# A gated state-space block followed by a routed two-expert feed-forward layer

A Trainium2 kernel in raw Bass, and a series of changes to it. Each change is traced through the code, then its result is given.

The kernel walks NC chunks of 512 tokens, and `steps` gives the tensor, Vector, ScalarE and Pool programs a prologue, a `Fori` loop over pairs of chunks, one last step and an epilogue. In the step for chunk f these engines finish the output projection and expert feed-forward of f while they run the input projection, convolution, scan and gating of chunk a = f + 1 and, except in the last step, the first normalisation of chunk a + 1. Most matmul operands are split into a high and a low part, and the products accumulate in the PSUM tensors `tok` and `blk`, while `turn` takes the transposes. SP loads `x_in`, keeps the residual in the two slots of `x_mid` and stores the result from there. Ordering between engines is explicit: semaphores only count upwards, and most waits compute their count from the chunk or pair number.

## The inputs

The reference program's inputs, by name, type and shape:

~~~text
L0_attn_x: float32 [8, 1024, 256]
L0_attn_w_in: float32 [256, 1024]
L0_attn_conv_w: float32 [512, 1, 4]
L0_attn_conv_b: float32 [512]
L0_attn_w_B: float32 [512, 16]
L0_attn_w_C: float32 [16, 512]
L0_attn_w_out: float32 [512, 256]
L0_ffn_Wr: float32 [256, 8]
L0_ffn_br: float32 [8]
L0_ffn_W1: float32 [8, 256, 256]
L0_ffn_b1: float32 [8, 256]
L0_ffn_W2: float32 [8, 256, 256]
L0_ffn_b2: float32 [8, 256]
~~~

## The kernel

This version passes the check below.

~~~python
from contextlib import ExitStack
import concourse.bass as bass
from concourse import mybir
ALU = mybir.AluOpType
ACT = mybir.ActivationFunctionType
F32 = mybir.dt.float32
F32R = mybir.dt.float32r
U32 = mybir.dt.uint32
P = 128
DECAY, GAIN = 0.9, 0.1
EPS = 1e-5
TOP_K = 2
def build_block(nc, x, w_in, conv_w, conv_b, w_B, w_C, w_out, Wr, br, W1, b1, W2, b2, out):
    B, S, D = x.shape
    DI = w_out.shape[0]
    NST = w_B.shape[1]
    TAPS = conv_w.shape[2]
    E = Wr.shape[1]
    CH = 512
    PER = S // CH
    NC = B * PER
    TT = CH // P
    KD = D // P
    JD = DI // P
    JF = TOP_K * KD
    HALO = TAPS - 1
    REP = P // (2 * NST)
    assert PER == 2 and TT == 4 and KD == 2 and JD == 4 and JF == 4 and NST == 16 and E == 8
    x_t = x.rearrange("b s d -> (b s) d").rearrange("(c n p) d -> c p n d", p=P, n=TT)
    out_t = out.rearrange("b s d -> (b s) d").rearrange("(c n p) d -> c p n d", p=P, n=TT)
    with ExitStack() as ctx:
        def sb(name, shape, dt=F32):
            return ctx.enter_context(nc.sbuf_tensor(name, shape, dt))
        def sem(name):
            return ctx.enter_context(nc.semaphore(name))
        ident = sb("ident", [P, P])
        decay = sb("decay", [P, CH])
        w_in_hi, w_in_lo = sb("w_in_hi", [P, KD, 2 * DI], F32R), sb("w_in_lo", [P, KD, 2 * DI], F32R)
        w_out_hi, w_out_lo = sb("w_out_hi", [P, JD, D], F32R), sb("w_out_lo", [P, JD, D], F32R)
        b_mix = sb("b_mix", [P, JD, P], F32R)
        c_mix = sb("c_mix", [P, DI], F32R)
        wb_raw = sb("wb_raw", [P, JD, NST])
        tap_w = sb("tap_w", [P, JD, TAPS])
        tap_b = sb("tap_b", [P, JD])
        w_router = sb("w_router", [P, KD, E])
        b_router = sb("b_router", [1, E])
        w1_all, w2_all = sb("w1_all", [P, E, KD * D]), sb("w2_all", [P, E, KD * D])
        b1_all = sb("b1_all", [P, E, KD])
        b2_all = sb("b2_all", [P, E, D])
        w1_hi, w1_lo = sb("w1_hi", [P, TOP_K, KD * D], F32R), sb("w1_lo", [P, TOP_K, KD * D], F32R)
        w2_hi, w2_lo = sb("w2_hi", [P, TOP_K, KD * D], F32R), sb("w2_lo", [P, TOP_K, KD * D], F32R)
        b1_sel = sb("b1_sel", [P, TOP_K, KD])
        b2_sum, b2_sel = sb("b2_sum", [P, D]), sb("b2_sel", [P, D])
        scores = sb("scores", [1, E])
        best = sb("best", [1, 8])
        expert = sb("expert", [1, 8], U32)
        x_in = sb("x_in", [P, TT, D])
        x_mid = sb("x_mid", [P, 2, TT, D])
        normed = sb("normed", [P, TT, D])
        stats1_t, stats2_t = sb("stats1_t", [P, TT, 6]), sb("stats2_t", [P, TT, 6])
        mean_var1, mean_var2 = sb("mean_var1", [P, TT, 2]), sb("mean_var2", [P, TT, 2])
        var_eps1, var_eps2 = sb("var_eps1", [P, TT]), sb("var_eps2", [P, TT])
        rstd1, rstd2 = sb("rstd1", [P, TT]), sb("rstd2", [P, TT])
        neg_mean = sb("neg_mean", [P, TT])
        minus_half = sb("minus_half", [P, TT])
        unused = sb("unused", [1, 1])
        xn1_hi, xn1_lo = sb("xn1_hi", [P, KD, CH], F32R), sb("xn1_lo", [P, KD, CH], F32R)
        xn2_hi, xn2_lo = sb("xn2_hi", [P, KD, CH], F32R), sb("xn2_lo", [P, KD, CH], F32R)
        first_tok = sb("first_tok", [P, KD])
        conv = sb("conv", [P, JD, CH + HALO])
        xc_hi, xc_lo = sb("xc_hi", [P, JD, CH], F32R), sb("xc_lo", [P, JD, CH], F32R)
        gate = sb("gate", [P, JD, CH])
        y_hi, y_lo = sb("y_hi", [P, JD, CH], F32R), sb("y_lo", [P, JD, CH], F32R)
        state = sb("state", [P, 2, CH])
        state_mix = sb("state_mix", [P, CH], F32R)
        hid = sb("hid", [P, JF, CH])
        hid_hi, hid_lo = sb("hid_hi", [P, JF, CH], F32R), sb("hid_lo", [P, JF, CH], F32R)
        turn = [ctx.enter_context(nc.psum_tensor(f"turn{k}", [P, CH], F32)) for k in range(KD)]
        tok = [ctx.enter_context(nc.psum_tensor(f"tok{h}", [P, CH], F32)) for h in range(2)]
        blk = [ctx.enter_context(nc.psum_tensor(f"blk{j}", [P, CH], F32)) for j in range(JD)]
        win_loaded = [sem("win_loaded0"), sem("win_loaded1")]
        wout_loaded = sem("wout_loaded")
        taps_loaded = sem("taps_loaded")
        mix_loaded = sem("mix_loaded")
        late_loaded = sem("late_loaded")
        e_loaded = sem("e_loaded")
        x_loaded = sem("x_loaded")
        res_loaded = [sem("res_loaded0"), sem("res_loaded1")]
        consts_set = sem("consts_set")
        w_hi_set = sem("w_hi_set")
        w_lo_set = sem("w_lo_set")
        z_out_lo_set = sem("z_out_lo_set")
        stat1_step, stat2_step = sem("stat1_step"), sem("stat2_step")
        stats1_ready = sem("stats1_ready")
        stats2_ready = sem("stats2_ready")
        rstd1_set, rstd2_set = sem("rstd1_set"), sem("rstd2_set")
        norm1_ready = sem("norm1_ready")
        norm2_ready = sem("norm2_ready")
        turned1, turned2 = sem("turned1"), sem("turned2")
        turned_first = sem("turned_first")
        t1_hi, t1_lo = sem("t1_hi"), sem("t1_lo")
        t2_hi, t2_lo = sem("t2_hi"), sem("t2_lo")
        xp_ready = sem("xp_ready")
        tap_first = sem("tap_first")
        edge_set = sem("edge_set")
        tap_added = sem("tap_added")
        silu_set = sem("silu_set")
        xc_hi_set, xc_lo_set = sem("xc_hi_set"), sem("xc_lo_set")
        z_ready = sem("z_ready")
        gate_set = sem("gate_set")
        u_ready, scanned = sem("u_ready"), sem("scanned")
        h_hi, h_lo = sem("h_hi"), sem("h_lo")
        c_ready = sem("c_ready")
        y_set = sem("y_set")
        y_hi_set, y_lo_set = sem("y_hi_set"), sem("y_lo_set")
        mixed = sem("mixed")
        mid_set = sem("mid_set")
        b2_added = sem("b2_added")
        first_set = sem("first_set")
        scored = sem("scored")
        route_step = sem("route_step")
        w1_hi_set, w1_lo_set = sem("w1_hi_set"), sem("w1_lo_set")
        w2_hi_set, w2_lo_set = sem("w2_hi_set"), sem("w2_lo_set")
        b1_set = sem("b1_set")
        b2_set = sem("b2_set")
        up_ready = sem("up_ready")
        gelu_set = sem("gelu_set")
        g_hi = sem("g_hi")
        g_lo = sem("g_lo")
        down_ready = sem("down_ready")
        done = sem("done")
        stored = [sem("stored0"), sem("stored1")]
        passed = sem("passed")
        raw_in = gate[:].rearrange("p j c -> p (j c)").rearrange("p (k c) -> p k c", k=KD)
        raw_out = hid[:, 0:JD * D // CH, :].rearrange("p h c -> p (h c)").rearrange("p (j c) -> p j c", j=JD)
        raw_c = hid[:, JF - 1, :]
        block = ctx.enter_context(nc.Block())
        def steps(eng, prologue, step, epilogue):
            prologue()
            with eng.Fori(0, NC // 2 - 1) as i:
                step(i * 2, 0, i, True)
                step(i * 2 + 1, 1, i, True)
            step(NC - 2, 0, NC // 2 - 1, False)
            epilogue()
        @block.sync
        def _(sp):
            sp.dma_start(x_in[:], x_t[0]).then_inc(x_loaded, 16)
            z_cols = slice(DI, 2 * DI)
            sp.dma_start(raw_in[:, :, z_cols], w_in[:, z_cols].rearrange("(k p) c -> p k c", p=P)).then_inc(win_loaded[1], 16)
            sp.dma_start(raw_out, w_out.rearrange("(j p) c -> p j c", p=P)).then_inc(wout_loaded, 16)
            sp.wait_ge(norm1_ready, 1)
            sp.dma_start(x_in[:], x_t[1]).then_inc(x_loaded, 16)
            sp.dma_start(x_mid[:, 0], x_t[0]).then_inc(res_loaded[0], 16)
            sp.dma_start(x_mid[:, 1], x_t[1]).then_inc(res_loaded[1], 16)
            sp.dma_start(w_router[:], Wr.rearrange("(k p) e -> p k e", p=P)).then_inc(late_loaded, 16)
            sp.dma_start(b_router[:], br.rearrange("(o e) -> o e", o=1)).then_inc(late_loaded, 16)
            with nc.allow_non_contiguous_dma(reason="a small transposed load, once"):
                sp.dma_start(b1_all[:], b1.rearrange("e (k p) -> p e k", p=P)).then_inc(late_loaded, 16)
            sp.dma_start(w1_all[:].rearrange("p e (k d) -> p e k d", k=KD),
                         W1.rearrange("e (k p) d -> p e k d", p=P)).then_inc(e_loaded, 16)
            sp.dma_start(w2_all[:].rearrange("p e (k d) -> p e k d", k=KD),
                         W2.rearrange("e (k p) d -> p e k d", p=P)).then_inc(e_loaded, 16)
            sp.dma_start(b2_all[:], b2.rearrange("(o e) d -> o e d", o=1).broadcast_to([P, E, D])).then_inc(e_loaded, 16)
            def fetch(c):
                sp.wait_ge(norm1_ready, c)
                sp.dma_start(x_in[:], x_t[c]).then_inc(x_loaded, 16)
            def store(f, q):
                sp.wait_ge(done, f * 2 + 4)
                sp.dma_start(out_t[f], x_mid[:, q]).then_inc(stored[q], 16)
            def refill(c, q, seq):
                sp.wait_ge(stored[q], seq * 16)
                sp.dma_start(x_mid[:, q], x_t[c]).then_inc(res_loaded[q], 16)
            def step(f, q, seq, ahead):
                if ahead:
                    fetch(f + 3)
                store(f, q)
                refill(f + 2, q, seq + 1)
            fetch(2)
            with sp.Fori(0, NC // 2 - 2) as i:
                step(i * 2, 0, i, True)
                step(i * 2 + 1, 1, i, True)
            step(NC - 4, 0, NC // 2 - 2, True)
            step(NC - 3, 1, NC // 2 - 2, False)
            store(NC - 2, 0)
            store(NC - 1, 1)
            for q in range(2):
                sp.wait_ge(stored[q], 16 * (NC // 2))
        @block.gpsimd
        def _(pool):
            nc.gpsimd.memset(minus_half[:], -0.5).then_inc(consts_set, 1)
            nc.gpsimd.memset(ident[:], 0.0).then_inc(consts_set, 1)
            nc.gpsimd.memset(decay[:], DECAY).then_inc(consts_set, 1)
            pool.wait_ge(consts_set, 3)
            nc.gpsimd.affine_select(out=ident[:], in_=ident[:], compare_op=ALU.not_equal, fill=1.0, base=0,
                                    pattern=[[-1, P]], channel_multiplier=1).then_inc(consts_set, 1)
            pool.wait_ge(consts_set, 4)
            def pow1(c):
                pool.wait_ge(stats1_ready, c + 1)
                nc.gpsimd.tensor_tensor(rstd1[:], var_eps1[:], minus_half[:], ALU.pow).then_inc(rstd1_set, 1)
            def norm1(c):
                pool.wait_ge(rstd1_set, c + 1)
                pool.sem_inc(passed, 1)
                for n in range(TT):
                    ins = nc.gpsimd.tensor_scalar(normed[:, n, :], x_in[:, n, :], neg_mean[:, n:n + 1],
                                                  rstd1[:, n:n + 1], ALU.add, ALU.mult)
                ins.then_inc(norm1_ready, 1)
            def pow2(f, h):
                pool.wait_ge(stats2_ready, f * 2 + h + 1)
                n = slice(2 * h, 2 * h + 2)
                nc.gpsimd.tensor_tensor(rstd2[:, n], var_eps2[:, n], minus_half[:, n], ALU.pow).then_inc(rstd2_set, 1)
            def split_conv(a, js):
                for j in js:
                    pool.wait_ge(xc_hi_set, a * JD + j + 1)
                    nc.gpsimd.tensor_tensor(xc_lo[:, j, :], conv[:, j, 0:CH], xc_hi[:, j, :].bitcast(F32),
                                            ALU.subtract).then_inc(xc_lo_set, 1)
            def choose_w2(seq):
                pool.wait_ge(e_loaded, 48)
                pool.wait_ge(route_step, seq * 3 + 3)
                pool.sem_inc(passed, 1)
                chosen = [nc.gpsimd.value_load(expert[0:1, t:t + 1], min_val=0, max_val=E - 1) for t in range(TOP_K)]
                for t in range(TOP_K):
                    raw = w2_all[:, bass.ds(chosen[t], 1), :].rearrange("p o c -> p (o c)")
                    nc.gpsimd.tensor_copy(w2_hi[:, t, :], raw).then_inc(w2_hi_set, 1)
                    pool.wait_ge(w2_hi_set, seq * TOP_K + t + 1)
                    pool.sem_inc(passed, 1)
                    nc.gpsimd.tensor_tensor(w2_lo[:, t, :], raw, w2_hi[:, t, :].bitcast(F32),
                                            ALU.subtract).then_inc(w2_lo_set, 1)
                return chosen
            def choose_b2(seq, chosen):
                rows = [b2_all[:, bass.ds(e, 1), :].rearrange("p o d -> p (o d)") for e in chosen]
                nc.gpsimd.tensor_tensor(b2_sum[:], rows[0], rows[1], ALU.add).then_inc(b2_set, 1)
                pool.wait_ge(b2_set, seq * 2 + 1)
                pool.sem_inc(passed, 1)
                nc.gpsimd.tensor_scalar(b2_sel[:], b2_sum[:], 1.0 / TOP_K, None, ALU.mult).then_inc(b2_set, 1)
            def split_y(a):
                for j in range(JD):
                    pool.wait_ge(y_hi_set, a * JD + j + 1)
                    nc.gpsimd.tensor_tensor(y_lo[:, j, :], gate[:, j, :], y_hi[:, j, :].bitcast(F32),
                                            ALU.subtract).then_inc(y_lo_set, 1)
            def add_b2(f, q, seq):
                if q == 0:
                    pool.wait_ge(b2_set, seq * 2 + 2)
                pool.wait_ge(norm2_ready, f * 2 + 2)
                for n in range(TT):
                    ins = nc.gpsimd.tensor_tensor(x_mid[:, q, n, :], x_mid[:, q, n, :], b2_sel[:], ALU.add)
                ins.then_inc(b2_added, 1)
            def prologue():
                def weights_lo(dst, src, his):
                    nc.gpsimd.tensor_tensor(dst, src, his.bitcast(F32), ALU.subtract).then_inc(z_out_lo_set, 1)
                pow1(0)
                norm1(0)
                pool.wait_ge(w_hi_set, 2)
                weights_lo(w_in_lo[:, :, DI:], raw_in[:, :, DI:], w_in_hi[:, :, DI:])
                split_conv(0, range(JD))
                pow1(1)
                pool.wait_ge(turned1, KD)
                norm1(1)
                pool.wait_ge(w_hi_set, 5 + REP)
                weights_lo(w_out_lo[:], raw_out, w_out_hi[:])
                split_y(0)
            def step(f, q, seq, more):
                a = f + 1
                split_conv(a, (0, 1))
                pow2(f, 0)
                split_conv(a, (2,))
                pow2(f, 1)
                split_conv(a, (3,))
                if q == 0:
                    chosen = choose_w2(seq)
                else:
                    add_b2(f, q, seq)
                if more:
                    pow1(a + 1)
                    pool.wait_ge(turned2, f * KD + KD)
                    norm1(a + 1)
                if q == 0:
                    choose_b2(seq, chosen)
                    add_b2(f, q, seq)
                split_y(a)
            def epilogue():
                f = NC - 1
                pow2(f, 0)
                pow2(f, 1)
                add_b2(f, 1, None)
            steps(pool, prologue, step, epilogue)
        @block.scalar
        def _(act):
            def hi(dst, src, scale=1.0):
                return nc.scalar.activation(dst, src, ACT.Copy, scale=scale)
            in_cols = [slice(part * DI, (part + 1) * DI) for part in range(2)]
            act.dma_start(raw_in[:, :, in_cols[0]],
                          w_in[:, in_cols[0]].rearrange("(k p) c -> p k c", p=P)).then_inc(win_loaded[0], 16)
            act.dma_start(tap_w[:], conv_w.rearrange("(j p) o t -> p j (o t)", p=P)).then_inc(taps_loaded, 16)
            with nc.allow_non_contiguous_dma(reason="a small transposed load, once"):
                act.dma_start(tap_b[:], conv_b.rearrange("(j p) -> p j", p=P)).then_inc(taps_loaded, 16)
            act.dma_start(wb_raw[:], w_B.rearrange("(j p) s -> p j s", p=P)).then_inc(mix_loaded, 16)
            for r in range(P // NST):
                act.dma_start(raw_c[r * NST:(r + 1) * NST, :], w_C).then_inc(mix_loaded, 16)
            for part, cols in enumerate(in_cols):
                act.wait_ge(win_loaded[part], 16)
                hi(w_in_hi[:, :, cols], raw_in[:, :, cols]).then_inc(w_hi_set, 1)
            def mix_hi():
                act.wait_ge(mix_loaded, 16 * (1 + P // NST))
                hi(state[:, 0, :], raw_c, GAIN).then_inc(w_hi_set, 1)
                for r in range(REP):
                    hi(b_mix[:, :, 2 * r * NST:(2 * r + 1) * NST], wb_raw[:]).then_inc(w_hi_set, 1)
                act.wait_ge(w_hi_set, 3 + REP)
                hi(c_mix[:], state[:, 0, :]).then_inc(w_hi_set, 1)
            def turn1_hi(c):
                for k in range(KD):
                    act.wait_ge(turned1, c * KD + k + 1)
                    hi(xn1_hi[:, k, :], turn[k][:]).then_inc(t1_hi, 1)
            def turn2_hi(f):
                for k in range(KD):
                    act.wait_ge(turned2, f * KD + k + 1)
                    hi(xn2_hi[:, k, :], turn[k][:]).then_inc(t2_hi, 1)
            def first_token(seq):
                act.wait_ge(turned_first, seq + 1)
                for k in range(KD):
                    hi(first_tok[:, k:k + 1], turn[k][:, 0:1]).then_inc(first_set, 1)
            def first_taps(a):
                act.wait_ge(edge_set, a + 1)
                for j in range(JD):
                    act.wait_ge(xp_ready, a * JD + j + 1)
                    nc.scalar.activation(conv[:, j, HALO:HALO + CH], blk[j][:], ACT.Identity, bias=tap_b[:, j:j + 1],
                                         scale=tap_w[:, j, 0:1]).then_inc(tap_first, 1)
            def silu(a, j):
                act.wait_ge(tap_added, a * JD * HALO + (j // 2) * 2 * HALO + 2 * (HALO - 1) + j % 2 + 1)
                nc.scalar.activation(conv[:, j, 0:CH], conv[:, j, 0:CH], ACT.Silu).then_inc(silu_set, 1)
            def silu_hi(a, j):
                act.wait_ge(silu_set, a * JD + j + 1)
                hi(xc_hi[:, j, :], conv[:, j, 0:CH]).then_inc(xc_hi_set, 1)
            def gates(a, j):
                act.wait_ge(z_ready, a * JD + j + 1)
                nc.scalar.activation(gate[:, j, :], blk[j][:], ACT.Silu).then_inc(gate_set, 1)
            def warm(func):
                nc.scalar.activation(unused[:], minus_half[0:1, 0:1], func)
            def choose_w1(t):
                e = nc.scalar.value_load(expert[0:1, t:t + 1], min_val=0, max_val=E - 1)
                hi(w1_hi[:, t, :], w1_all[:, bass.ds(e, 1), :].rearrange("p o c -> p (o c)")).then_inc(w1_hi_set, 1)
            def gelus(f):
                for j in range(JF + 1):
                    if j < JF:
                        act.wait_ge(up_ready, f * JF + j + 1)
                        nc.scalar.activation(hid[:, j, :], blk[j][:], ACT.Gelu,
                                             bias=b1_sel[:, j // KD, j % KD:j % KD + 1]).then_inc(gelu_set, 1)
                    if j > 0:
                        act.wait_ge(gelu_set, f * JF + j)
                        hi(hid_hi[:, j - 1, :], hid[:, j - 1, :]).then_inc(g_hi, 1)
            def state_hi(a, qa):
                act.wait_ge(scanned, a + 1)
                hi(state_mix[:], state[:, qa, :]).then_inc(h_hi, 1)
            def y_his(a):
                for j in range(JD):
                    act.wait_ge(y_set, a * JD + j + 1)
                    hi(y_hi[:, j, :], gate[:, j, :]).then_inc(y_hi_set, 1)
            def prologue():
                turn1_hi(0)
                act.wait_ge(consts_set, 1)
                act.wait_ge(taps_loaded, 32)
                first_taps(0)
                warm(ACT.Silu)
                for j in range(JD):
                    silu(0, j)
                    silu_hi(0, j)
                    if j == 1:
                        mix_hi()
                act.wait_ge(w_lo_set, 1)
                act.wait_ge(z_out_lo_set, 1)
                for j in range(JD):
                    gates(0, j)
                act.wait_ge(wout_loaded, 16)
                hi(w_out_hi[:], raw_out).then_inc(w_hi_set, 1)
                state_hi(0, 0)
                turn1_hi(1)
                y_his(0)
            def step(f, q, seq, more):
                a, qa = f + 1, 1 - q
                first_taps(a)
                silu(a, 0)
                silu(a, 1)
                silu_hi(a, 0)
                silu_hi(a, 1)
                gates(a, 0)
                silu(a, 2)
                silu(a, 3)
                silu_hi(a, 2)
                if q == 0:
                    first_token(seq)
                silu_hi(a, 3)
                gates(a, 1)
                gates(a, 2)
                if q == 0:
                    act.wait_ge(e_loaded, 48)
                    act.wait_ge(route_step, seq * 3 + 3)
                    act.sem_inc(passed, 1)
                    choose_w1(0)
                gates(a, 3)
                turn2_hi(f)
                if q == 0:
                    choose_w1(1)
                warm(ACT.Gelu)
                state_hi(a, qa)
                if q == 0:
                    act.wait_ge(b1_set, seq + 1)
                gelus(f)
                y_his(a)
                if more:
                    turn1_hi(a + 1)
                warm(ACT.Silu)
            def epilogue():
                turn2_hi(NC - 1)
                gelus(NC - 1)
            steps(act, prologue, step, epilogue)
        @block.vector
        def _(dve):
            def lo(dst, src, hi):
                return nc.vector.tensor_tensor(dst, src, hi.bitcast(F32), ALU.subtract)
            dve.sem_inc(done, 2)
            def stats1(c):
                dve.wait_ge(x_loaded, c * 16 + 16)
                for n in range(TT):
                    ins = nc.vector.bn_stats(stats1_t[:, n, :], x_in[:, n, :])
                ins.then_inc(stat1_step, 1)
                if not (isinstance(c, int) and c == 0):
                    dve.wait_ge(norm1_ready, c)
                dve.wait_ge(stat1_step, c * 2 + 1)
                dve.sem_inc(passed, 1)
                for n in range(TT):
                    ins = nc.vector.bn_aggr(mean_var1[:, n, :], stats1_t[:, n, :])
                ins.then_inc(stat1_step, 1)
                dve.wait_ge(stat1_step, c * 2 + 2)
                nc.vector.tensor_scalar(neg_mean[:], mean_var1[:, :, 0], -1.0, None, ALU.mult)
                nc.vector.tensor_scalar(var_eps1[:], mean_var1[:, :, 1], EPS, None, ALU.add).then_inc(stats1_ready, 1)
            def residual(f, q, seq, h):
                if h == 0:
                    dve.wait_ge(res_loaded[q], seq * 16 + 16)
                dve.wait_ge(mixed, f * 2 + h + 1)
                rows = x_mid[:, q, 2 * h:2 * h + 2, :].rearrange("p n d -> p (n d)")
                nc.vector.tensor_tensor(rows, tok[h][:], rows, ALU.add).then_inc(mid_set, 1)
            def stats2(f, q, h, between=(None, None)):
                dve.wait_ge(mid_set, f * 2 + h + 1)
                tiles = (2 * h, 2 * h + 1)
                for n in tiles:
                    ins = nc.vector.bn_stats(stats2_t[:, n, :], x_mid[:, q, n, :])
                ins.then_inc(stat2_step, 1)
                if between[0]:
                    between[0]()
                dve.wait_ge(stat2_step, f * 4 + 2 * h + 1)
                dve.sem_inc(passed, 1)
                for n in tiles:
                    ins = nc.vector.bn_aggr(mean_var2[:, n, :], stats2_t[:, n, :])
                ins.then_inc(stat2_step, 1)
                if between[1]:
                    between[1]()
                dve.wait_ge(stat2_step, f * 4 + 2 * h + 2)
                nc.vector.tensor_scalar(var_eps2[:, 2 * h:2 * h + 2], mean_var2[:, 2 * h:2 * h + 2, 1], EPS, None,
                                        ALU.add).then_inc(stats2_ready, 1)
            def norm2(f, q, h):
                dve.wait_ge(rstd2_set, f * 2 + h + 1)
                for n in (2 * h, 2 * h + 1):
                    ins = nc.vector.tensor_scalar(normed[:, n, :], x_mid[:, q, n, :], mean_var2[:, n, 0:1],
                                                  rstd2[:, n:n + 1], ALU.subtract, ALU.mult)
                ins.then_inc(norm2_ready, 1)
            def turn1_lo(c):
                for k in range(KD):
                    dve.wait_ge(t1_hi, c * KD + k + 1)
                    lo(xn1_lo[:, k, :], turn[k][:], xn1_hi[:, k, :]).then_inc(t1_lo, 1)
            def turn2_lo(f):
                for k in range(KD):
                    dve.wait_ge(t2_hi, f * KD + k + 1)
                    lo(xn2_lo[:, k, :], turn[k][:], xn2_hi[:, k, :]).then_inc(t2_lo, 1)
            def tap(a, j, t):
                if t == 1:
                    dve.wait_ge(tap_first, a * JD + j + 1)
                else:
                    dve.wait_ge(tap_added, a * JD * HALO + j // 2 * 2 * HALO + (t - 2) * 2 + j % 2 + 1)
                cols = conv[:, j, HALO - t:HALO - t + CH]
                nc.vector.scalar_tensor_tensor(cols, blk[j][:], tap_w[:, j, t:t + 1], cols, ALU.mult,
                                               ALU.add).then_inc(tap_added, 1)
            def taps(a, pair):
                for t in range(1, TAPS):
                    tap(a, 2 * pair, t)
                    tap(a, 2 * pair + 1, t)
            def hidden_lo(f):
                for j in range(JF):
                    dve.wait_ge(g_hi, f * JF + j + 1)
                    lo(hid_lo[:, j, :], hid[:, j, :], hid_hi[:, j, :]).then_inc(g_lo, 1)
            def edge(c, opens):
                if opens:
                    src = tap_b[:].rearrange("p (j o) -> p j o", o=1).broadcast_to([P, JD, HALO])
                else:
                    src = conv[:, :, CH:CH + HALO]
                if not (isinstance(c, int) and c == 0):
                    dve.wait_ge(xc_lo_set, c * JD)
                nc.vector.tensor_copy(conv[:, :, 0:HALO], src).then_inc(edge_set, 1)
            def scan(a, qa):
                dve.wait_ge(u_ready, a + 1)
                start = 0.0 if qa == 0 else state[:, 0, CH - 1:CH]
                nc.vector.tensor_tensor_scan(state[:, qa, :], decay[:], tok[1][:], start, ALU.mult,
                                             ALU.add).then_inc(scanned, 1)
            def state_lo(a, qa):
                dve.wait_ge(h_hi, a + 1)
                lo(state_mix[P // 2:P, :], state[P // 2:P, qa, :], state_mix[P // 2:P, :]).then_inc(h_lo, 1)
            def ys(a):
                for j in range(JD):
                    dve.wait_ge(c_ready, a * JD + j + 1)
                    nc.vector.tensor_tensor(gate[:, j, :], blk[j][:], gate[:, j, :], ALU.mult).then_inc(y_set, 1)
            def finish(f, q, h):
                dve.wait_ge(down_ready, f * 2 + h + 1)
                dve.wait_ge(b2_added, f + 1)
                rows = x_mid[:, q, 2 * h:2 * h + 2, :].rearrange("p n d -> p (n d)")
                nc.vector.scalar_tensor_tensor(rows, tok[h][:], 1.0 / TOP_K, rows, ALU.mult, ALU.add).then_inc(done, 1)
            def route(seq):
                dve.wait_ge(late_loaded, 48)
                dve.wait_ge(scored, seq + 1)
                nc.vector.tensor_tensor(scores[:], tok[0][0:1, 0:E], b_router[:], ALU.add).then_inc(route_step, 1)
                dve.wait_ge(route_step, seq * 3 + 1)
                dve.sem_inc(passed, 1)
                nc.vector.max(best[:], scores[:]).then_inc(route_step, 1)
                dve.wait_ge(route_step, seq * 3 + 2)
                dve.sem_inc(passed, 1)
                nc.vector.max_index(expert[:], best[:], scores[:]).then_inc(route_step, 1)
            def read_choice(seq, t):
                if t == 0:
                    dve.wait_ge(e_loaded, 48)
                    dve.wait_ge(route_step, seq * 3 + 3)
                    dve.sem_inc(passed, 1)
                return nc.vector.value_load(expert[0:1, t:t + 1], min_val=0, max_val=E - 1)
            def choose_w1(seq, e, t):
                dve.wait_ge(w1_hi_set, seq * TOP_K + t + 1)
                lo(w1_lo[:, t, :], w1_all[:, bass.ds(e, 1), :].rearrange("p o c -> p (o c)"),
                   w1_hi[:, t, :]).then_inc(w1_lo_set, 1)
            def choose_b1(seq, chosen):
                for t, e in enumerate(chosen):
                    ins = nc.vector.tensor_copy(b1_sel[:, t, :], b1_all[:, bass.ds(e, 1), :].rearrange("p o k -> p (o k)"))
                ins.then_inc(b1_set, 1)
            def prologue():
                stats1(0)
                dve.wait_ge(w_hi_set, 1)
                lo(w_in_lo[:, :, 0:DI], raw_in[:, :, 0:DI], w_in_hi[:, :, 0:DI]).then_inc(w_lo_set, 1)
                turn1_lo(0)
                dve.wait_ge(taps_loaded, 32)
                edge(0, True)
                taps(0, 0)
                taps(0, 1)
                stats1(1)
                dve.wait_ge(w_hi_set, 4 + REP)
                for r in range(REP):
                    lo(b_mix[:, :, (2 * r + 1) * NST:(2 * r + 2) * NST], wb_raw[:],
                       b_mix[:, :, 2 * r * NST:(2 * r + 1) * NST]).then_inc(w_lo_set, 1)
                for r in (P // 4, 3 * P // 4):
                    rows = slice(r, r + P // 4)
                    lo(c_mix[rows, :], state[rows, 0, :], c_mix[rows, :]).then_inc(w_lo_set, 1)
                edge(1, False)
                dve.wait_ge(consts_set, 4)
                scan(0, 0)
                state_lo(0, 0)
                turn1_lo(1)
                ys(0)
            def step(f, q, seq, more):
                a, qa = f + 1, 1 - q
                taps(a, 0)
                tap(a, 2, 1)
                tap(a, 3, 1)
                residual(f, q, seq, 0)
                tap(a, 2, 2)
                if q == 0:
                    stats2(f, q, 0, (lambda: tap(a, 3, 2), None))
                    tap(a, 2, 3)
                    norm2(f, q, 0)
                    tap(a, 3, 3)
                else:
                    stats2(f, q, 0, (lambda: tap(a, 3, 2), lambda: tap(a, 2, 3)))
                    tap(a, 3, 3)
                    norm2(f, q, 0)
                residual(f, q, seq, 1)
                stats2(f, q, 1)
                if q == 0:
                    route(seq)
                norm2(f, q, 1)
                if q == 0:
                    first = read_choice(seq, 0)
                    choose_w1(seq, first, 0)
                turn2_lo(f)
                scan(a, qa)
                if q == 0:
                    second = read_choice(seq, 1)
                    choose_w1(seq, second, 1)
                    choose_b1(seq, (first, second))
                state_lo(a, qa)
                if more:
                    edge(a + 1, qa == 1)
                    stats1(a + 1)
                hidden_lo(f)
                ys(a)
                if more:
                    turn1_lo(a + 1)
                finish(f, q, 0)
                finish(f, q, 1)
            def epilogue():
                f = NC - 1
                for h in range(2):
                    residual(f, 1, NC // 2 - 1, h)
                    stats2(f, 1, h)
                norm2(f, 1, 0)
                norm2(f, 1, 1)
                turn2_lo(f)
                hidden_lo(f)
                finish(f, 1, 0)
                finish(f, 1, 1)
            steps(dve, prologue, step, epilogue)
        @block.tensor
        def _(pe):
            mm = nc.tensor.matmul
            def turns(tiles, sem_out):
                for k in range(KD):
                    for t in tiles:
                        ins = nc.tensor.transpose(turn[k][:, t * P:(t + 1) * P], normed[:, t, k * P:(k + 1) * P],
                                                  ident[:])
                    if sem_out is not None:
                        ins.then_inc(sem_out, 1)
                return ins
            def turns1(c):
                pe.wait_ge(norm1_ready, c + 1)
                turns(range(TT), turned1)
            def project(j, whi, wlo, his, los, ready, c, sem_out):
                dst = blk[j][:]
                for k in range(KD):
                    if ready is not None:
                        pe.wait_ge(ready[0], c * KD + k + 1)
                    mm(dst, whi(k), his(k), start=(k == 0), stop=False)
                    mm(dst, wlo(k), his(k), start=False, stop=False)
                for k in range(KD):
                    if ready is not None:
                        pe.wait_ge(ready[1], c * KD + k + 1)
                    ins = mm(dst, whi(k), los(k), start=False, stop=(k == KD - 1))
                ins.then_inc(sem_out, 1)
            def in_proj(a, j, part, sem_out):
                cols = slice(part * DI + j * P, part * DI + (j + 1) * P)
                project(j, lambda k: w_in_hi[:, k, cols], lambda k: w_in_lo[:, k, cols],
                        lambda k: xn1_hi[:, k, :], lambda k: xn1_lo[:, k, :],
                        (t1_hi, t1_lo) if part == 0 and j == 0 else None, a, sem_out)
            def xp(a):
                for j in range(JD):
                    if not (isinstance(a, int) and a == 0):
                        pe.wait_ge(y_set, a * JD - JD + j + 1)
                    in_proj(a, j, 0, xp_ready)
            def z(a, j):
                pe.wait_ge(tap_added, a * JD * HALO + (j // 2) * 2 * HALO + 2 * (HALO - 1) + j % 2 + 1)
                in_proj(a, j, 1, z_ready)
            def up(f, q, seq):
                for j in range(JF):
                    if q == 0 and j % KD == 0:
                        pe.wait_ge(w1_lo_set, seq * TOP_K + j // KD + 1)
                    if not (isinstance(f, int) and f == NC - 1):
                        pe.wait_ge(gate_set, f * JD + JD + j + 1)
                    t, m = j // KD, j % KD
                    project(j, lambda k: w1_hi[:, t, k * D + m * P:k * D + (m + 1) * P],
                            lambda k: w1_lo[:, t, k * D + m * P:k * D + (m + 1) * P],
                            lambda k: xn2_hi[:, k, :], lambda k: xn2_lo[:, k, :],
                            (t2_hi, t2_lo) if j == 0 else None, f, up_ready)
            def tokens(h, j, last, his, los, whi, wlo):
                for n in range(2):
                    rows = slice((2 * h + n) * P, (2 * h + n + 1) * P)
                    dst = tok[h][:, n * D:(n + 1) * D]
                    mm(dst, his[:, j, rows], whi, start=(j == 0 and n == 0), stop=False, skip_group_check=True)
                    mm(dst, his[:, j, rows], wlo, start=False, stop=False, skip_group_check=True)
                    ins = mm(dst, los[:, j, rows], whi, start=False, stop=(last and n == 1), skip_group_check=True)
                return ins
            def down(f, h, js=range(JF)):
                for j in js:
                    if h == 0:
                        pe.wait_ge(g_lo, f * JF + j + 1)
                    t, cols = j // KD, slice(j % KD * D, (j % KD + 1) * D)
                    ins = tokens(h, j, j == JF - 1, hid_hi, hid_lo, w2_hi[:, t, cols], w2_lo[:, t, cols])
                if js[-1] == JF - 1:
                    ins.then_inc(down_ready, 1)
            def out_proj(f, h):
                pe.wait_ge(done, f * 2 + h + 1)
                for j in range(JD):
                    if h == 0:
                        pe.wait_ge(y_lo_set, f * JD + j + 1)
                    ins = tokens(h, j, j == JD - 1, y_hi, y_lo, w_out_hi[:, j, :], w_out_lo[:, j, :])
                ins.then_inc(mixed, 1)
            def state_in_hi(a):
                for j in range(JD):
                    pe.wait_ge(xc_hi_set, a * JD + j + 1)
                    mm(tok[1][:], b_mix[:, j, :], xc_hi[:, j, :], start=(j == 0), stop=False)
            def state_in_lo(a):
                for j in range(JD):
                    pe.wait_ge(xc_lo_set, a * JD + j + 1)
                    ins = mm(tok[1][:], b_mix[:, j, :], xc_lo[:, j, :], start=False, stop=(j == JD - 1))
                ins.then_inc(u_ready, 1)
            def state_out(a, js):
                pe.wait_ge(h_lo, a + 1)
                for j in js:
                    if not (isinstance(a, int) and a == 0):
                        pe.wait_ge(gelu_set, (a - 1) * JF + j + 1)
                    mm(blk[j][:], c_mix[:, j * P:(j + 1) * P], state_mix[:], start=True,
                       stop=True).then_inc(c_ready, 1)
            def prologue():
                pe.wait_ge(consts_set, 4)
                turns1(0)
                pe.wait_ge(w_lo_set, 1)
                xp(0)
                pe.wait_ge(z_out_lo_set, 1)
                for j in range(JD):
                    z(0, j)
                pe.wait_ge(w_lo_set, 3 + REP)
                state_in_hi(0)
                state_in_lo(0)
                turns1(1)
                pe.wait_ge(gate_set, JD)
                state_out(0, range(JD))
                pe.wait_ge(z_out_lo_set, 2)
                pe.wait_ge(late_loaded, 48)
            def step(f, q, seq, more):
                a = f + 1
                xp(a)
                out_proj(f, 0)
                out_proj(f, 1)
                z(a, 0)
                z(a, 1)
                if q == 1:
                    z(a, 2)
                pe.wait_ge(norm2_ready, f * 2 + 1)
                ins = turns(range(2), None)
                if q == 0:
                    ins.then_inc(turned_first, 1)
                    z(a, 2)
                    pe.wait_ge(first_set, seq * KD + KD)
                    for k in range(KD):
                        ins = mm(tok[0][0:1, 0:E], first_tok[:, k:k + 1], w_router[:, k, :], start=(k == 0),
                                 stop=(k == KD - 1))
                    ins.then_inc(scored, 1)
                z(a, 3)
                pe.wait_ge(mid_set, f * 2 + 2)
                state_in_hi(a)
                pe.wait_ge(norm2_ready, f * 2 + 2)
                turns(range(2, TT), turned2)
                state_in_lo(a)
                up(f, q, seq)
                state_out(a, range(JD - 1))
                if q == 0:
                    pe.wait_ge(w2_lo_set, seq * TOP_K + TOP_K)
                down(f, 0, (0,))
                state_out(a, (JD - 1,))
                down(f, 0, range(1, JF))
                if more:
                    turns1(a + 1)
                down(f, 1)
            def epilogue():
                f = NC - 1
                out_proj(f, 0)
                out_proj(f, 1)
                pe.wait_ge(norm2_ready, 2 * NC)
                turns(range(TT), turned2)
                pe.wait_ge(y_set, NC * JD)
                up(f, 1, None)
                down(f, 0)
                down(f, 1)
            steps(pe, prologue, step, epilogue)
_INS = ["L0_attn_x", "L0_attn_w_in", "L0_attn_conv_w", "L0_attn_conv_b", "L0_attn_w_B", "L0_attn_w_C",
        "L0_attn_w_out", "L0_ffn_Wr", "L0_ffn_br", "L0_ffn_W1", "L0_ffn_b1", "L0_ffn_W2", "L0_ffn_b2"]
def kernel(**inputs):
    import numpy as _np
    import concourse.bacc as _bacc
    from concourse import mybir as _mybir
    from concourse.bass_utils import run_bass_kernel_spmd as _run
    nc = _bacc.Bacc("TRN2", target_bir_lowering=False, num_devices=1)
    arrays, args = {}, []
    for name in _INS:
        a = _np.ascontiguousarray(inputs[name])
        arrays[f"in_{name}"] = a
        args.append(nc.dram_tensor(f"in_{name}", a.shape, _mybir.dt.from_np(a.dtype), kind="ExternalInput").ap())
    shape = inputs["L0_attn_x"].shape
    args.append(nc.dram_tensor("out_0", shape, F32, kind="ExternalOutput").ap())
    build_block(nc, *args)
    r = _run(nc, [arrays], core_ids=[0])
    return r.results[0]["out_0"]
~~~

## The check

Each version is built for the chip and then run in the instruction-level simulator with its race detector on. The run must end, and the outputs must be finite and agree with the reference within bounds. A version can fail by a data race (a PSUM bank conflict among them), a semaphore race, a deadlock, NaN or inf, wrong values, a read of memory that it has not written, or a refusal by the build. The simulator fills memory that was never written with NaN and refuses most reads of bytes that still belong to an earlier tile.

## Change 1, to the kernel above

This one passes the check and is taken as given; a later change starts from it.

~~~diff
--- before.py
+++ after.py
@@ -130,6 +130,11 @@
         down_ready = sem("down_ready")
         done = sem("done")
         stored = [sem("stored0"), sem("stored1")]
+        half_turned = sem("half_turned")
+        half_t2_hi, half_t2_lo = sem("half_t2_hi"), sem("half_t2_lo")
+        half_up = sem("half_up")
+        half_gelu, half_g_hi = sem("half_gelu"), sem("half_g_hi")
+        half_g_lo = sem("half_g_lo")
         passed = sem("passed")
         raw_in = gate[:].rearrange("p j c -> p (j c)").rearrange("p (k c) -> p k c", k=KD)
         raw_out = hid[:, 0:JD * D // CH, :].rearrange("p h c -> p (h c)").rearrange("p (j c) -> p j c", j=JD)
~~~

## Change 2, on top of change 1

~~~diff
--- before.py
+++ after.py
@@ -139,6 +139,13 @@
         raw_in = gate[:].rearrange("p j c -> p (j c)").rearrange("p (k c) -> p k c", k=KD)
         raw_out = hid[:, 0:JD * D // CH, :].rearrange("p h c -> p (h c)").rearrange("p (j c) -> p j c", j=JD)
         raw_c = hid[:, JF - 1, :]
+        HT = CH // 2
+        def half_cols(h):
+            return slice(h * HT, (h + 1) * HT)
+        def half_turn(h):
+            return turn[h][:].rearrange("p (k t) -> p k t", k=KD)
+        def half_blk(h, j):
+            return blk[2 * h + j // 2][:, j % 2 * HT:(j % 2 + 1) * HT]
         block = ctx.enter_context(nc.Block())
         def steps(eng, prologue, step, epilogue):
             prologue()
@@ -187,9 +194,11 @@
             step(NC - 4, 0, NC // 2 - 2, True)
             step(NC - 3, 1, NC // 2 - 2, False)
             store(NC - 2, 0)
-            store(NC - 1, 1)
-            for q in range(2):
-                sp.wait_ge(stored[q], 16 * (NC // 2))
+            for h in range(2):
+                sp.wait_ge(done, NC * 2 + h + 1)
+                sp.dma_start(out_t[NC - 1][:, 2 * h:2 * h + 2, :], x_mid[:, 1, 2 * h:2 * h + 2, :]).then_inc(stored[1], 16)
+            sp.wait_ge(stored[0], 16 * (NC // 2))
+            sp.wait_ge(stored[1], 16 * (NC // 2 + 1))
         @block.gpsimd
         def _(pool):
             nc.gpsimd.memset(minus_half[:], -0.5).then_inc(consts_set, 1)
@@ -414,8 +423,24 @@
                     turn1_hi(a + 1)
                 warm(ACT.Silu)
             def epilogue():
-                turn2_hi(NC - 1)
-                gelus(NC - 1)
+                warm(ACT.Gelu)
+                def turn2_half(h):
+                    act.wait_ge(half_turned, h + 1)
+                    hi(xn2_hi[:, :, half_cols(h)], half_turn(h)).then_inc(half_t2_hi, 1)
+                def gelu_pair(h, first):
+                    for j in (first, first + 1):
+                        act.wait_ge(half_up, h * JF + first + 2)
+                        nc.scalar.activation(hid[:, j, half_cols(h)], half_blk(h, j), ACT.Gelu,
+                                             bias=b1_sel[:, j // KD, j % KD:j % KD + 1]).then_inc(half_gelu, 1)
+                    for j in (first, first + 1):
+                        act.wait_ge(half_gelu, h * JF + j + 1)
+                        hi(hid_hi[:, j, half_cols(h)], hid[:, j, half_cols(h)]).then_inc(half_g_hi, 1)
+                turn2_half(0)
+                gelu_pair(0, 0)
+                turn2_half(1)
+                gelu_pair(0, 2)
+                gelu_pair(1, 0)
+                gelu_pair(1, 2)
             steps(act, prologue, step, epilogue)
         @block.vector
         def _(dve):
@@ -605,13 +630,25 @@
                 finish(f, q, 1)
             def epilogue():
                 f = NC - 1
-                for h in range(2):
-                    residual(f, 1, NC // 2 - 1, h)
-                    stats2(f, 1, h)
+                def turn2_half_lo(h):
+                    dve.wait_ge(half_t2_hi, h + 1)
+                    lo(xn2_lo[:, :, half_cols(h)], half_turn(h), xn2_hi[:, :, half_cols(h)]).then_inc(half_t2_lo, 1)
+                def hidden_half_lo(h, js):
+                    for j in js:
+                        dve.wait_ge(half_g_hi, h * JF + j + 1)
+                        lo(hid_lo[:, j, half_cols(h)], hid[:, j, half_cols(h)],
+                           hid_hi[:, j, half_cols(h)]).then_inc(half_g_lo, 1)
+                residual(f, 1, NC // 2 - 1, 0)
+                stats2(f, 1, 0)
                 norm2(f, 1, 0)
+                residual(f, 1, NC // 2 - 1, 1)
+                stats2(f, 1, 1)
+                turn2_half_lo(0)
                 norm2(f, 1, 1)
-                turn2_lo(f)
-                hidden_lo(f)
+                hidden_half_lo(0, (0, 1))
+                turn2_half_lo(1)
+                hidden_half_lo(0, (2, 3))
+                hidden_half_lo(1, range(JF))
                 finish(f, 1, 0)
                 finish(f, 1, 1)
             steps(dve, prologue, step, epilogue)
@@ -658,8 +695,7 @@
                 for j in range(JF):
                     if q == 0 and j % KD == 0:
                         pe.wait_ge(w1_lo_set, seq * TOP_K + j // KD + 1)
-                    if not (isinstance(f, int) and f == NC - 1):
-                        pe.wait_ge(gate_set, f * JD + JD + j + 1)
+                    pe.wait_ge(gate_set, f * JD + JD + j + 1)
                     t, m = j // KD, j % KD
                     project(j, lambda k: w1_hi[:, t, k * D + m * P:k * D + (m + 1) * P],
                             lambda k: w1_lo[:, t, k * D + m * P:k * D + (m + 1) * P],
@@ -759,12 +795,32 @@
                 f = NC - 1
                 out_proj(f, 0)
                 out_proj(f, 1)
-                pe.wait_ge(norm2_ready, 2 * NC)
-                turns(range(TT), turned2)
                 pe.wait_ge(y_set, NC * JD)
-                up(f, 1, None)
-                down(f, 0)
-                down(f, 1)
+                for h in range(2):
+                    pe.wait_ge(norm2_ready, f * 2 + h + 1)
+                    for k in range(KD):
+                        for t in range(2):
+                            ins = nc.tensor.transpose(half_turn(h)[:, k, t * P:(t + 1) * P],
+                                                      normed[:, 2 * h + t, k * P:(k + 1) * P], ident[:])
+                    ins.then_inc(half_turned, 1)
+                    pe.wait_ge(half_t2_hi, h + 1)
+                    for j in range(JF):
+                        t, dst, cols = j // KD, half_blk(h, j), half_cols(h)
+                        his = [w1_hi[:, t, k * D + j % KD * P:k * D + (j % KD + 1) * P] for k in range(KD)]
+                        los = [w1_lo[:, t, k * D + j % KD * P:k * D + (j % KD + 1) * P] for k in range(KD)]
+                        for k in range(KD):
+                            mm(dst, his[k], xn2_hi[:, k, cols], start=(k == 0), stop=False)
+                            mm(dst, los[k], xn2_hi[:, k, cols], start=False, stop=False)
+                        pe.wait_ge(half_t2_lo, h + 1)
+                        for k in range(KD):
+                            ins = mm(dst, his[k], xn2_lo[:, k, cols], start=False, stop=(k == KD - 1))
+                        ins.then_inc(half_up, 1)
+                for h in range(2):
+                    for j in range(JF):
+                        pe.wait_ge(half_g_lo, h * JF + j + 1)
+                        t, cols = j // KD, slice(j % KD * D, (j % KD + 1) * D)
+                        ins = tokens(h, j, j == JF - 1, hid_hi, hid_lo, w2_hi[:, t, cols], w2_lo[:, t, cols])
+                    ins.then_inc(down_ready, 1)
             steps(pe, prologue, step, epilogue)
 _INS = ["L0_attn_x", "L0_attn_w_in", "L0_attn_conv_w", "L0_attn_conv_b", "L0_attn_w_B", "L0_attn_w_C",
         "L0_attn_w_out", "L0_ffn_Wr", "L0_ffn_br", "L0_ffn_W1", "L0_ffn_b1", "L0_ffn_W2", "L0_ffn_b2"]
~~~

The change runs the last chunk's feed-forward in two token halves, packing two half-width groups into each `blk` bank, and stores its output in two halves. Two things are to be checked: whether each `half_up` wait in `gelu_pair` covers both groups of the bank it reads, and whether `turn2_half_lo(0)`, placed before `norm2(f, 1, 1)`, waits only on work that can already finish.

`half_blk(h, j)` places groups `first` and `first + 1` in one bank, `blk[2 * h + first // 2]`. The tensor engine raises `half_up` on each group's last matmul, four times per half. `h * JF + first + 2` is reached only when group `first + 1` is complete, so the wait covers both groups.

`turn2_half_lo(0)` waits for `half_t2_hi` = 1. ScalarE raises it after `half_turned` = 1, which needs `norm2_ready` = `f * 2 + 1` from `norm2(f, 1, 0)`, earlier on the Vector queue. Nothing in that chain needs `norm2(f, 1, 1)`, so this wait can end.

The third place is ScalarE's passage from the last step to the epilogue. `step` ends with `warm(ACT.Silu)` whatever `more` is, and the epilogue now opens with `warm(ACT.Gelu)`. Both write `unused[:]`, neither raises a semaphore, and no `act.wait_ge` stands between them. Elsewhere `gelus(f)` or `silu_hi` puts a wait on a later ScalarE instruction between two `warm` calls. Here the second write is unordered behind the first, a data race. No line reads `unused`, so a chip would not be harmed; only the check's rule is broken.

Verdict: it fails with a data race.

Result: the version failed with a data race.

~~~text
RaceCondition: Single-core race (core 0)
WRITE(unused) without proper synchronization with prior op WRITE(unused) which is Activation instruction #602, but this WRITE is only synchronized with Activation instructions through #597.
Prior Instruction I-923 : ACT Activation out=[dt.float32@unused_set:[[1, 1], [1, 1]]] in=[dt.float32@minus_half_set:[[4, 1], [1, 1]], 0, 1, 0] func=ActivationFunctionType.Silu 
Current Instruction I-924 : ACT Activation out=[dt.float32@unused_set:[[1, 1], [1, 1]]] in=[dt.float32@minus_half_set:[[4, 1], [1, 1]], 0, 1, 0] func=ActivationFunctionType.Gelu 
~~~

## Change 3, to the kernel above

~~~diff
--- before.py
+++ after.py
@@ -542,9 +542,6 @@
                 turn1_lo(0)
                 dve.wait_ge(taps_loaded, 32)
                 edge(0, True)
-                taps(0, 0)
-                taps(0, 1)
-                stats1(1)
                 dve.wait_ge(w_hi_set, 4 + REP)
                 for r in range(REP):
                     lo(b_mix[:, :, (2 * r + 1) * NST:(2 * r + 2) * NST], wb_raw[:],
~~~

The change removes `taps(0, 0)`, `taps(0, 1)` and `stats1(1)` from the Vector prologue, leaving `edge(0, True)` followed directly by the wait on `w_hi_set`. Two things are to be checked: whether `tap_added` reaches the counts that `silu(0, j)` and `z(0, j)` wait for, and whether `stats1_ready` reaches the count that Pool's `pow1(1)` waits for.

`tap_added` is raised only in `tap`, and `step` spells out taps 1 to 3, so HALO is 3. The removed calls held chunk 0's 12 increments. `silu(0, 0)` and `z(0, 0)` both wait for 2 * (HALO - 1) + 1 = 5, and the prologue now leaves the count at 0. ScalarE stops at `silu(0, 0)`, and the tensor engine stops at `z(0, 0)` after `xp(0)`.

`stats1_ready` is 1 after `stats1(0)`, and `pow1(1)` waits for 2; the next call, `stats1(a + 1)`, is in Vector's `step`. Pool does not get that far. `split_conv(0, range(JD))` comes first and waits for `xc_hi_set` = 1, which `silu_hi(0, 0)` raises behind the stopped `silu(0, 0)`.

The circle closes at Vector. After `edge(0, True)` it waits for `w_hi_set` at `4 + REP` = 8. The `w_in_hi` copies give 2, and the other six come from `mix_hi()`, which ScalarE calls after `silu(0, 1)`. ScalarE needs `tap_added` = 5, and the only `tap` calls left are in Vector's `step`, behind this very wait. The kernel deadlocks.

Verdict: it deadlocks.

Result: the version deadlocked.

~~~text
DeadlockException: Deadlock detected!
simulate(): machine quiescent with 64 timeline(s) still parked — deadlock:
  core 0 I-1623: parked on DeviceAcquire { device: Engine { engine: PE, component: WAIT_STAGE }, role: OTHER, parts: DeviceParts { mask: 65535, mode: 0 } }
  core 0 I-1623: parked on SemWait { wait: SyncWait { sync_type: semaphore, id: 132, ant_name: Some("tap_added"), wait_mode: sem_ge_imm, wait_value: Some(5), wait_reg: None }, receive_overhead_ns: 29 }
  core 0 I-1624: parked on DeviceAcquire { device: Engine { engine: PE, component: WAIT_STAGE }, role: OTHER, parts: DeviceParts { mask: 65535, mode: 0 } }
  core 0 I-1625: parked on DeviceAcquire { device: Engine { engine: PE, component: WAIT_STAGE }, role: OTHER, parts: DeviceParts { mask: 65535, mode: 0 } }
[cut]
~~~

## Change 4, to the kernel above

~~~diff
--- before.py
+++ after.py
@@ -182,9 +182,11 @@
             step(NC - 4, 0, NC // 2 - 2, True)
             step(NC - 3, 1, NC // 2 - 2, False)
             store(NC - 2, 0)
-            store(NC - 1, 1)
-            for q in range(2):
-                sp.wait_ge(stored[q], 16 * (NC // 2))
+            for h in range(2):
+                sp.wait_ge(done, NC * 2 + h + 1)
+                sp.dma_start(out_t[NC - 1][:, 2 * h:2 * h + 2, :], x_mid[:, 1, 2 * h:2 * h + 2, :]).then_inc(stored[1], 16)
+            sp.wait_ge(stored[0], 16 * (NC // 2))
+            sp.wait_ge(stored[1], 16 * (NC // 2 + 1))
         @block.gpsimd
         def _(pool):
             nc.gpsimd.memset(minus_half[:], -0.5).then_inc(consts_set, 1)
~~~

The change stores the last chunk in two DMAs of two token tiles each, and raises the final `stored[1]` wait by 16. Two things are to be checked: whether `done` at `NC * 2 + h + 1` implies that `finish(f, 1, h)` has written the rows of `x_mid` being stored, and whether all increments of `stored[1]` sum to exactly `16 * (NC // 2 + 1)`.

`done` starts with `dve.sem_inc(done, 2)` and rises by one on each `finish`, called for h = 0 and then h = 1 of every chunk. After `finish(NC - 1, 1, 0)` it is 2 + 2·(NC - 1) + 1 = 2·NC + 1, and after h = 1 it is 2·NC + 2. These equal `NC * 2 + h + 1`. Each increment is attached to the `finish` instruction, and the Trainium skill's page "PSUM — Partial Sum Buffer" states that such an update fires on completion. `finish(NC - 1, 1, h)` writes `x_mid[:, 1, 2h:2h+2, :]`, exactly the rows stored. The write for h = 1 touches other rows, so it may overlap the first DMA.

`stored[1]` receives 16 from each `store` of an odd chunk from 1 to NC - 3, which is NC // 2 - 1 stores, and 32 from the two halves. The sum is 16·(NC // 2 + 1), the awaited value. The halves share a semaphore, but only the full total is awaited, so it implies that both landed. The last `refill` of slot 1 asks for 16·(NC // 2 - 1), which the earlier stores alone supply. `stored[0]` keeps its NC // 2 stores.

Verdict: it passes the check.

Result: the version passed the check.
